# Gated cross-attention followed by routed LoRA feed-forward, in split-precision matmuls

A Trainium2 kernel in raw Bass, and a series of changes to it. Each change is traced through the code, then its result is given.

The kernel normalises `x`, projects it and the context to Q, K and V, and runs 64 attention units: 16 groups of two heads by two batch halves. Operands are split into a high `F32R` part by the scalar engine and a low part by the vector or gpsimd engine, and the PE sums three products per tile. Group 0 and group `G - 1` are unrolled and a `Fori(1, G - 1)` loop on each engine runs the groups between; output tiles are added into `acc` by `add_out`. A gated feed-forward stage with a routed LoRA follows, reusing many SBUF buffers and PSUM banks under new names. All order between engines comes from counting semaphores, most waited on at a count computed from the unit, group or tile number.

## The inputs

The reference program's inputs, by name, type and shape:

~~~text
x: float32 [8, 128, 512]
ctx_4096: float32 [8, 128, 512]
mask_BxSxS2_bk0: bool [8, 128, 128]
g_xattn: float32 [1]
g_ffn: float32 [1]
L0_xattn_position_bias: float32 [32, 128, 128]
L0_xattn_ln_weight: float32 [512]
L0_xattn_w_q: float32 [4096, 512]
L0_xattn_w_k: float32 [4096, 512]
L0_xattn_w_v: float32 [4096, 512]
L0_xattn_w_out: float32 [512, 4096]
L0_ffn_base_W: float32 [512, 512]
L0_ffn_base_b: float32 [512]
L0_ffn_router_W: float32 [15, 512]
L0_ffn_router_b: float32 [15]
L0_ffn_A: float32 [8, 16, 512]
L0_ffn_B: float32 [8, 512, 16]
L0_ffn_expert_map: int32 [15]
~~~

## The kernel

This version passes the check below. Parts that the changes do not touch are left out, as marked.

~~~python
from contextlib import ExitStack
import concourse.bass as bass
from concourse import mybir
F32 = mybir.dt.float32
F32R = mybir.dt.float32r
U8 = mybir.dt.uint8
I32 = mybir.dt.int32
ALU = mybir.AluOpType
ACT = mybir.ActivationFunctionType
AX = mybir.AxisListType
P = 128
B, S, D = 8, 128, 512
H, DH = 32, 128
DC = D // P
HALVES = 2
BH = B // HALVES
TH = BH * S
G = H // 2
UNITS = 4 * G
NR, E, R = 15, 8, 16
ER = E * R
RW = ER + 16
LN_EPS = 1e-5
RMS_EPS = 1e-5
LORA_SCALE = 2.0
MASKED = 2.0 ** 100
def build(nc, x, ctxT, mask, g_xattn, g_ffn, bias, lnw, wqk, wv, wo, baseT, base_b, loraR, router_b,
          lora_B, expert_map, out):
    with ExitStack() as ctx:
        def sb(name, shape, dt=F32):
            return ctx.enter_context(nc.sbuf_tensor(name, shape, dt))
        def psum(name, shape):
            return ctx.enter_context(nc.psum_tensor(name, shape, F32))
        def sem(name):
            return ctx.enter_context(nc.semaphore(name))
        xT_hi, xT_lo = sb("xT_hi", [P, DC, B * S], F32R), sb("xT_lo", [P, DC, B * S], F32R)
        cT_hi, cT_lo = sb("cT_hi", [P, DC, B * S], F32R), sb("cT_lo", [P, DC, B * S], F32R)
        acc = sb("acc", [P, B, D])
        qk_raw = sb("qk_raw", [P, 2, 2, DC, DH])
        qk_hi, qk_lo = sb("qk_hi", [P, 2, 2, DC, DH], F32R), sb("qk_lo", [P, 2, 2, DC, DH], F32R)
# ... lines 41 to 54 left out
        s_sb = sb("s_sb", [P, BH, S])
        p_exp = sb("p_exp", [P, BH, S])
        p_norm = sb("p_norm", [P, BH, S])
        small_a = sb("small_a", [P, TH])
        a_rest = sb("a_rest", [P, TH])
        stage = sb("stage", [P, DC, D])
        row_bc = sb("row_bc", [P, D])
        ident = sb("ident", [P, P])
        valid = sb("valid", [P, B])
# ... lines 64 to 73 left out
        norm_scale = sb("norm_scale", [P, 2, BH])
        mask8 = p_norm.ap().rearrange("p a b -> p (a b)")[:, 0:B * S // 4].bitcast(U8)
        mask8 = mask8.rearrange("p (b k) -> p b k", b=B)
        rb_bc = sb("rb_bc", [P, NR])
        emap = sb("emap", [P, NR], I32)
# ... lines 79 to 87 left out
        chosen = sb("chosen", [P, BH, NR])
        picked = small_s.ap().rearrange("p a b -> p (a b)")[:, 0:BH * E * NR]
        picked = picked.rearrange("p (i e n) -> p i e n", i=BH, e=E)
        we = sb("we", [P, BH, E])
        QP = psum("QP", [P, TH])
        Kb = psum("Kb", [P, TH])
        Vb = psum("Vb", [P, 2, 2 * DH])
        Ob = psum("Ob", [P, D])
        Sb = psum("Sb", [P, BH, 2, S])
        Ab = psum("Ab", [P, BH, 2, S])
        ld_c = [sem(f"ld_c{c}") for c in range(DC)] + [sem("ld_cB")]
        ld_x = [sem(f"ld_x{j}") for j in range(BH)] + [sem("ld_xB")]
        ld_o = sem("ld_o")
        ld_wv = sem("ld_wv")
        ld_qk = [sem("ld_qk0"), sem("ld_qk1")]
        ld_bias = [sem("ld_bias0"), sem("ld_bias1")]
        ld_lnw, ld_mask, ld_gate = sem("ld_lnw"), sem("ld_mask"), sem("ld_gate")
        ld_small, ld_base, ld_lora, ld_loraB = sem("ld_small"), sem("ld_base"), sem("ld_lora"), sem("ld_loraB")
        ld_x2 = [sem("ld_x2A"), sem("ld_x2B")]
        ld_bb = sem("ld_bb")
        stored = [sem("stored0"), sem("stored1")]
        ident_zero, ident_done, consts_done = sem("ident_zero"), sem("ident_done"), sem("consts_done")
# ... lines 110 to 112 left out
        mean_done, scale_done = sem("mean_done"), sem("scale_done")
        centred_done, xn_done, hidden_done = (sem(n) for n in (
            "centred_done", "xn_done", "hidden_done"))
        xt_psum, x_hi_done, x_lo_done = sem("xt_psum"), sem("x_hi_done"), sem("x_lo_done")
        tanh_done, mask_done, valid_done = sem("tanh_done"), sem("mask_done"), sem("valid_done")
# ... lines 118 to 139 left out
        block = ctx.enter_context(nc.Block())
        def reached(eng, s, n):
            if not isinstance(n, int) or n > 0:
                eng.wait_ge(s, n)
        def f32(ap):
            return ap.bitcast(F32)
        def rows(half):
            return slice(half * TH, (half + 1) * TH)
        def tok(j):
            return slice(j * S, (j + 1) * S)
        def out_tiles_before(u, half, p):
            return 2 * (u - p) - 4
        w_base_hi = qk_hi.ap().rearrange("p a b c d -> p (a b c d)").rearrange("p (c n) -> p c n", c=DC)
        w_base_lo = qk_lo.ap().rearrange("p a b c d -> p (a b c d)").rearrange("p (c n) -> p c n", c=DC)
        x_again = [qk_raw.ap().rearrange("p a b c d -> p (a b c d)").rearrange("p (c n) -> p c n", c=DC),
                   stage[:, :, :]]
        y_ring = [v_raw.ap().rearrange("p a b -> p (a b)")[:, 0:D], v_raw.ap().rearrange("p a b -> p (a b)")[:, D:2 * D]]
        xn_at = [small_a[:, :], a_rest[:, :], s_sb.ap().rearrange("p a b -> p (a b)"),
                 p_exp.ap().rearrange("p a b -> p (a b)")]
        w_loraB_hi = V_hi[:, 0:2, :].rearrange("p a b -> p (a b)")
        w_loraB_lo = V_lo[:, 0:2, :].rearrange("p a b -> p (a b)")
        yT_bank = [QP[:, :], Kb[:, :]]
        RL = [Vb.ap().rearrange("p a b -> p (a b)")[:, 0:2 * RW].rearrange("p (i n) -> p i n", i=2),
              Ob[:, 0:2 * RW].rearrange("p (i n) -> p i n", i=2)]
        base_bank = [Sb.ap().rearrange("p a b c -> p (a b c)")[:, 0:D], Sb.ap().rearrange("p a b c -> p (a b c)")[:, D:2 * D],
                     Ab.ap().rearrange("p a b c -> p (a b c)")[:, 0:D], Ab.ap().rearrange("p a b c -> p (a b c)")[:, D:2 * D]]
        xT_bank = 2 * (base_bank[2:] + [Ob[:, :], base_bank[0]])
        xT_bank[7] = base_bank[2]
        V_bank1 = base_bank[1].rearrange("p (a b) -> p a b", a=2)
        late_bank = {2 * UNITS - 7: Vb.ap().rearrange("p a b -> p (a b)"), 2 * UNITS - 5: Vb.ap().rearrange("p a b -> p (a b)"),
                     2 * UNITS - 4: QP[:, :], 2 * UNITS - 3: Kb[:, :], 2 * UNITS - 2: QP[:, :], 2 * UNITS - 1: Kb[:, :]}
        hw = p_norm
        hwT_hi, hwT_lo = Q_hi, Q_lo
        x1b = [s_sb.ap().rearrange("p a b -> p (a b)"), bm.ap().rearrange("p a b -> p (a b)")]
        out_ring = [p_exp.ap().rearrange("p a b -> p (a b)"), bms.ap().rearrange("p a b -> p (a b)")]
        @block.sync
        def _(sp):
            sp.dma_start(v_raw[:, :, :], wv[0, :, :, :]).then_inc(ld_wv, 16)
            for c in range(DC):
                sp.dma_start(stage[:, c, :], ctxT[:, c, rows(0)]).then_inc(ld_c[c], 16)
            for j in range(BH):
                sp.dma_start(acc[:, j, :], x[:, j, :]).then_inc(ld_x[j], 16)
            sp.dma_start(mask8, mask).then_inc(ld_mask, 16)
            sp.dma_start(qk_raw[:, 0, :, :, :], wqk[0, :, :, :, :]).then_inc(ld_qk[0], 16)
            sp.dma_start(row_bc[:, :], lnw.broadcast_to([P, D])).then_inc(ld_lnw, 16)
            sp.dma_start(qk_raw[:, 1, :, :, :], wqk[1, :, :, :, :]).then_inc(ld_qk[1], 16)
            sp.dma_start(bias_sb[:, 0, :], bias[0, :, :]).then_inc(ld_bias[0], 16)
            sp.dma_start(acc[:, BH:B, :], x[:, BH:B, :]).then_inc(ld_x[BH], 16)
            sp.wait_ge(c_lo_done, DC)
            sp.dma_start(stage[:, :, :], ctxT[:, :, rows(1)]).then_inc(ld_c[DC], 16)
            sp.dma_start(bias_sb[:, 1, :], bias[1, :, :]).then_inc(ld_bias[1], 16)
            sp.dma_start(o_raw[:, :, :], wo[0, :, :, :]).then_inc(ld_o, 16)
            sp.dma_start(gate[:, 0:1], g_xattn.broadcast_to([P, 1])).then_inc(ld_gate, 16)
            sp.dma_start(gate[:, 1:2], g_ffn.broadcast_to([P, 1])).then_inc(ld_gate, 16)
            sp.dma_start(rb_bc[:, :], router_b.broadcast_to([P, NR])).then_inc(ld_small, 16)
            sp.dma_start(emap[:, :], expert_map.broadcast_to([P, NR])).then_inc(ld_small, 16)
            def next_group(g):
                sp.wait_ge(qk_lo_done, 2 * g + 1)
                sp.dma_start(qk_raw[:, 0, :, :, :], wqk[2 * g + 2, :, :, :, :]).then_inc(ld_qk[0], 16)
                sp.wait_ge(wv_lo_done, g + 1)
                sp.dma_start(v_raw[:, :, :], wv[g + 1, :, :, :]).then_inc(ld_wv, 16)
                sp.wait_ge(qk_lo_done, 2 * g + 2)
                sp.dma_start(qk_raw[:, 1, :, :, :], wqk[2 * g + 3, :, :, :, :]).then_inc(ld_qk[1], 16)
                sp.wait_ge(bm_done, 4 * g + 3)
                sp.dma_start(bias_sb[:, 0, :], bias[2 * g + 2, :, :]).then_inc(ld_bias[0], 16)
                sp.wait_ge(bm_done, 4 * g + 4)
                sp.dma_start(bias_sb[:, 1, :], bias[2 * g + 3, :, :]).then_inc(ld_bias[1], 16)
                sp.wait_ge(wo_lo_done, g + 1)
                sp.dma_start(o_raw[:, :, :], wo[g + 1, :, :, :]).then_inc(ld_o, 16)
            next_group(0)
            sp.wait_ge(c_lo_done, 2 * DC)
            sp.dma_start(stage[:, :, :], baseT).then_inc(ld_base, 16)
            with sp.Fori(1, G - 1) as g:
                next_group(g)
            sp.wait_ge(xn_done, B)
            sp.dma_start(row_bc[:, :], base_b.broadcast_to([P, D])).then_inc(ld_bb, 16)
            sp.wait_ge(wv_lo_done, G)
            sp.dma_start(v_raw[:, :, 0:RW], loraR).then_inc(ld_lora, 16)
            sp.wait_ge(qk_lo_done, 2 * G)
            sp.dma_start(x_again[0], x[:, 0:BH, :]).then_inc(ld_x2[0], 16)
            sp.wait_ge(wo_lo_done, G)
            sp.dma_start(o_raw[:, 0, :], lora_B).then_inc(ld_loraB, 16)
            sp.wait_ge(f_w_lo, 3)
            sp.dma_start(x_again[1], x[:, BH:B, :]).then_inc(ld_x2[1], 16)
            for j in range(B):
                sp.wait_ge(f_out, j + 1)
                sp.dma_start(out[:, j, :], out_ring[j % 2]).then_inc(stored[j % 2], 16)
            for done in stored:
                sp.wait_ge(done, 16 * (B // 2))
        @block.gpsimd
        def _(pool):
# ... lines 231 to 237 left out
            def split_qk_lo(n, p):
                pool.wait_ge(qk_hi_done, n + 1)
                pool.tensor_tensor(qk_lo[:, p, :, :, :], qk_raw[:, p, :, :, :], f32(qk_hi[:, p, :, :, :]),
                                   ALU.subtract).then_inc(qk_lo_done, 1)
            def split_wv_lo(g):
                pool.wait_ge(wv_hi_done, g + 1)
                pool.tensor_tensor(v_lo[:, :, :], v_raw[:, :, :], f32(v_hi[:, :, :]),
                                   ALU.subtract).then_inc(wv_lo_done, 1)
            def root(h):
                pool.wait_ge(stats_done, 3 * h + 1)
                pool.tensor_tensor(rstd[:, h, :], rstd_in[:, h, :], half_neg[:, :], ALU.pow).then_inc(rstd_done, 1)
                pool.wait_ge(stats_done, 3 * h + 3)
                pool.tensor_tensor(rms_r[:, h, :], rms_in[:, h, :], half_neg[:, :], ALU.pow).then_inc(rms_done, 1)
            def bias_and_mask(g, s):
# ... lines 252 to 258 left out
                pool.tensor_tensor(bm[:, :, :], maskneg[:, half * BH:(half + 1) * BH, :],
                                   one.broadcast_to([P, BH, S]), ALU.add).then_inc(bm_done, 1)
            def step(g, s):
                t, first = 4 * g + s, isinstance(g, int) and g == 0
                if not (first and t < 1):
                    reached(pool, s_done, t - 1)
                    pool.wait_ge(small_s_done, t)
                    pool.wait_ge(bm_done, t)
                    pool.tensor_tensor(bms[:, :, :], bm[:, :, :], small_s[:, :, :], ALU.add).then_inc(bms_done, 1)
                if not (first and t < 2):
                    a_remainder(t - 2, ((s - 2) % 4) // 2, s % 2)
                if s == 3 and not (isinstance(g, int) and g == G - 1):
                    split_qk_lo(2 * g + 2, 0)
                if s == 0 and not first:
                    split_qk_lo(2 * g + 1, 1)
                bias_and_mask(g, s)
                if s == 2 and not (isinstance(g, int) and g == G - 1):
                    split_wv_lo(g + 1)
            def a_remainder(u, half, p):
                reached(pool, a_lo_done, u)
                pool.wait_ge(small_a_done, u + 1)
                pool.wait_ge(a_hi_done, u + 1)
                pool.tensor_tensor(a_rest[:, :], small_a[:, :], f32(A_hi[:, half, p, :]),
                                   ALU.subtract).then_inc(a_rest_done, 1)
            def context_lo(c):
                pool.wait_ge(c_hi_done, DC + c + 1)
                pool.tensor_tensor(cT_lo[:, c, rows(1)], stage[:, c, :], f32(cT_hi[:, c, rows(1)]),
                                   ALU.subtract).then_inc(c_lo_done, 1)
            split_wv_lo(0)
            root(0)
            split_qk_lo(0, 0)
            split_qk_lo(1, 1)
            step(0, 0)
            context_lo(0)
            root(1)
            for c in range(1, DC):
                context_lo(c)
            for s in range(1, 4):
                step(0, s)
            with pool.Fori(1, G - 1) as g:
                for s in range(4):
                    step(g, s)
            for s in range(4):
                step(G - 1, s)
            def bms_last():
                reached(pool, s_done, UNITS - 1)
                pool.wait_ge(small_s_done, UNITS)
                pool.wait_ge(bm_done, UNITS)
                pool.tensor_tensor(bms[:, :, :], bm[:, :, :], small_s[:, :, :], ALU.add).then_inc(bms_done, 1)
            def late_low(n, dst, src, hi):
                pool.wait_ge(f_w_hi, n + 1)
                pool.tensor_tensor(dst, src, f32(hi), ALU.subtract).then_inc(f_w_lo, 1)
            def late_root(h):
                pool.wait_ge(f_stat, h + 1)
                pool.tensor_tensor(rstd[:, h, :], rstd_in[:, h, :], half_neg[:, :], ALU.pow).then_inc(f_rstd, 1)
# ... lines 314 to 322 left out
            for j in range(B):
# ... lines 324 to 327 left out
                if j < 2:
                    pool.wait_ge(exp_done, UNITS)
                    pool.wait_ge(bms_done, UNITS)
                pool.tensor_tensor(x1b[j % 2], acc[:, j, :], row_bc[:, :], ALU.add).then_inc(f_x1b, 1)
        @block.scalar
        def _(act):
            def high(dst, src, done):
                act.activation(dst, src, ACT.Copy).then_inc(done, 1)
            def context_hi(h, c):
                act.wait_ge(ld_c[c if h == 0 else DC], 16)
                high(cT_hi[:, c, rows(h)], stage[:, c, :], c_hi_done)
            def centred(j):
                h, i = j // BH, j % BH
                act.wait_ge(mean_done, h + 1)
                act.activation(acc[:, j, :], acc[:, j, :], ACT.Identity,
                               bias=negmean[:, h, i:i + 1]).then_inc(centred_done, 1)
            def hidden(j):
                h, i = j // BH, j % BH
                act.wait_ge(rstd_done, h + 1)
                act.wait_ge(xn_done, j + 1)
                act.activation(acc[:, j, :], acc[:, j, :], ACT.Identity,
                               scale=rstd[:, h, i:i + 1]).then_inc(hidden_done, 1)
            def x_hi(j):
                act.wait_ge(xt_psum, j + 1)
                high(xT_hi[:, :, tok(j)], xT_bank[j].rearrange("p (c n) -> p c n", c=DC), x_hi_done)
            def split_qk_hi(g, p):
                act.wait_ge(ld_qk[p], 16 * (g + 1))
                reached(act, k_done, 4 * g - 1 + p)
                high(qk_hi[:, p, :, :, :], qk_raw[:, p, :, :, :], qk_hi_done)
            def split_wv_hi(g):
                act.wait_ge(ld_wv, 16 * (g + 1))
                reached(act, v_done, 4 * g)
                high(v_hi[:, :, :], v_raw[:, :, :], wv_hi_done)
            def split_wo_hi(g):
                act.wait_ge(ld_o, 16 * (g + 1))
                reached(act, o_done, 8 * g)
                high(o_hi[:, :, :], o_raw[:, :, :], wo_hi_done)
            def small_scores(u):
                act.wait_ge(scores_done, u + 1)
                reached(act, bms_done, u)
                act.activation(small_s[:, :, :], Sb[:, :, 1, :], ACT.Copy).then_inc(small_s_done, 1)
            def attention_hi(u, half, p):
                act.wait_ge(pv_done, u + 1)
                reached(act, o_done, out_tiles_before(u, half, p))
                high(A_hi[:, half, p, :].rearrange("p (b q) -> p b q", b=BH), Ab[:, :, 0, :], a_hi_done)
                reached(act, a_rest_done, u)
                act.activation(small_a[:, :].rearrange("p (b q) -> p b q", b=BH), Ab[:, :, 1, :],
                               ACT.Copy).then_inc(small_a_done, 1)
            def exponentials(u):
                act.wait_ge(max_done, u + 1)
                reached(act, norm_done, u)
                for i in range(BH):
                    last = act.activation(p_exp[:, i, :], s_sb[:, i, :], ACT.Exp, bias=negmax[:, i:i + 1],
                                          accum_out=rowsum[:, i:i + 1])
                last.then_inc(exp_done, 1)
            def probs_hi(u):
                act.wait_ge(pt_done, u + 1)
                reached(act, pv_done, u)
                high(P_hl[:, :, 0, :], QP[:, :].rearrange("p (b q) -> p b q", b=BH), p_hi_done)
            def v_piece_hi(v, i):
                act.wait_ge(v_done, v + 1)
                if i == 0:
                    reached(act, pv_done, v - 2)
                if i == 2:
                    reached(act, pv_done, v - 2)
                bank = V_bank1 if isinstance(v, int) and v == 1 else Vb[:, :, :]
                high(V_hi[:, 2 * i:2 * i + 2, :], bank, v_hi_done)
            def q_hi(t):
                act.wait_ge(q_done, t + 1)
                reached(act, scores_done, t)
                high(Q_hi[:, :], QP[:, :], q_hi_done)
            def k_hi(t):
                act.wait_ge(k_done, t + 1)
                reached(act, scores_done, t)
                high(K_hl[:, :, 0, :], Kb[:, :].rearrange("p (b k) -> p b k", b=BH), k_hi_done)
            def step(g, s):
                t = 4 * g + s
                first, last = (isinstance(g, int) and g == n for n in (0, G - 1))
                small_scores(t - 1)
                if first and s == 1:
                    q_hi(t)
                    for j in range(BH, B):
                        x_hi(j)
                    exponentials(t - 1)
                else:
                    attention_hi(t - 2, ((s - 2) % 4) // 2, s % 2)
                    exponentials(t - 1)
                    q_hi(t)
                if last and s == 3:
                    feed_forward_hi(0)
                    feed_forward_hi(1)
                k_hi(t)
                if first and s < 3:
                    hidden(BH + 2 * s - 2)
                    hidden(BH + 2 * s - 1)
                if s == 3 and not last:
                    split_qk_hi(g + 1, 0)
                if s == 0:
                    split_qk_hi(g, 1)
                probs_hi(t - 1)
                if not (last and s == 3):
                    v_piece_hi(t + 1, (s + 1) % 4)
                if s == 2:
                    if not last:
                        split_wv_hi(g + 1)
                    split_wo_hi(g)
            def feed_forward_hi(n):
                if n == 0:
                    act.wait_ge(ld_lora, 16)
                    act.wait_ge(v_done, UNITS)
                    high(v_hi[:, :, 0:RW], v_raw[:, :, 0:RW], f_w_hi)
                elif n == 1:
                    act.wait_ge(ld_base, 16)
                    act.wait_ge(k_done, UNITS - 1)
                    high(w_base_hi[:, 0:2, :], stage[:, 0:2, :], f_w_hi)
                elif n == 2:
                    act.wait_ge(k_done, UNITS)
                    high(w_base_hi[:, 2:4, :], stage[:, 2:4, :], f_w_hi)
                else:
                    act.wait_ge(ld_loraB, 16)
                    act.wait_ge(pv_done, UNITS - 2)
                    high(w_loraB_hi, o_raw[:, 0, :], f_w_hi)
            split_wv_hi(0)
            for c in range(DC):
                context_hi(0, c)
            centred(0)
            split_qk_hi(0, 0)
            centred(1)
            v_piece_hi(0, 0)
            centred(2)
            centred(3)
            split_qk_hi(0, 1)
            v_piece_hi(1, 1)
            for j in range(BH):
                x_hi(j)
            hidden(0)
            hidden(1)
            hidden(2)
            k_hi(0)
            for c in range(DC):
                context_hi(1, c)
            q_hi(0)
            hidden(3)
            for j in range(BH, B):
                centred(j)
            for s in range(1, 4):
                step(0, s)
                if s == 1:
                    act.wait_ge(ld_gate, 32)
                    act.activation(tgate[:, :], gate[:, :], ACT.Tanh).then_inc(tanh_done, 1)
            with act.Fori(1, G - 1) as g:
                for s in range(4):
                    step(g, s)
            for s in range(4):
                step(G - 1, s)
            def y_hi(j):
                act.wait_ge(f_yt, j + 1)
                high(xT_hi[:, :, tok(j)], yT_bank[j % 2].rearrange("p (c n) -> p c n", c=DC), f_yhi)
            def route_exp(h):
                act.wait_ge(f_lg, h + 1)
                act.activation(le[:, :, :], lg[:, :, :], ACT.Exp).then_inc(f_exp, 1)
            def hw_hi(h):
                act.wait_ge(f_hwt, h + 1)
                reached(act, f_base, BH * h)
                high(hwT_hi[:, :], Kb[:, :], f_hwhi)
            small_scores(UNITS - 1)
            attention_hi(UNITS - 2, 1, 0)
# ... lines 495 to 508 left out
        def _(dve):
            def low(dst, src, hi, done):
                dve.tensor_tensor(dst, src, f32(hi), ALU.subtract).then_inc(done, 1)
            def context_lo(c):
                dve.wait_ge(c_hi_done, c + 1)
                low(cT_lo[:, c, rows(0)], stage[:, c, :], cT_hi[:, c, rows(0)], c_lo_done)
            def layernorm_stats(h):
                for i in range(BH):
                    dve.wait_ge(ld_x[i if h == 0 else BH], 16)
                    dve.bn_stats(bn6[:, h, i, :], acc[:, BH * h + i, :]).then_inc(bn_done, 1)
                for i in range(BH):
                    dve.wait_ge(bn_done, 2 * BH * h + i + 1)
                    dve.bn_aggr(mv[:, h, i, :], bn6[:, h, i, :]).then_inc(bn_done, 1)
                dve.wait_ge(bn_done, 2 * BH * (h + 1))
                dve.tensor_scalar(rstd_in[:, h, :], mv[:, h, :, 1], LN_EPS, None, ALU.add).then_inc(stats_done, 1)
                dve.tensor_scalar(negmean[:, h, :], mv[:, h, :, 0], -1.0, None, ALU.mult).then_inc(mean_done, 1)
            def rms_stats(h):
                dve.wait_ge(rstd_done, h + 1)
                dve.tensor_tensor(rms_in[:, h, :], mv[:, h, :, 1], rstd[:, h, :], ALU.mult).then_inc(ms_done, 1)
                dve.wait_ge(ms_done, h + 1)
                dve.tensor_tensor(rms_in[:, h, :], rms_in[:, h, :], rstd[:, h, :], ALU.mult).then_inc(stats_done, 1)
                dve.wait_ge(stats_done, 3 * h + 2)
                dve.tensor_scalar(rms_in[:, h, :], rms_in[:, h, :], RMS_EPS, None, ALU.add).then_inc(stats_done, 1)
            def norm_scales(h):
                dve.wait_ge(rms_done, h + 1)
                dve.tensor_tensor(norm_scale[:, h, :], rstd[:, h, :], rms_r[:, h, :], ALU.mult).then_inc(scale_done, 1)
            def normed(j):
# ... lines 536 to 541 left out
                if j >= BH:
                    dve.wait_ge(xt_psum, j - BH + 1)
                dve.scalar_tensor_tensor(out=xn_at[j % BH], in0=acc[:, j, :], scalar=norm_scale[:, h, i:i + 1],
                                         in1=row_bc[:, :], op0=ALU.mult, op1=ALU.mult).then_inc(xn_done, 1)
            def x_lo(j):
                dve.wait_ge(x_hi_done, j + 1)
                low(xT_lo[:, :, tok(j)], xT_bank[j].rearrange("p (c n) -> p c n", c=DC),
                    xT_hi[:, :, tok(j)], x_lo_done)
            def mask_valid():
                dve.wait_ge(ld_mask, 16)
                dve.tensor_reduce(valid[:, :], mask8, AX.X, ALU.max).then_inc(valid_done, 1)
            def mask_negative():
                dve.tensor_scalar(maskneg[:, :, :], mask8, 1.0, MASKED, ALU.subtract, ALU.mult).then_inc(mask_done, 1)
            def scores(u):
                reached(dve, exp_done, u)
                dve.wait_ge(bms_done, u + 1)
                dve.tensor_tensor(s_sb[:, :, :], Sb[:, :, 0, :], bms[:, :, :], ALU.add).then_inc(s_done, 1)
                dve.wait_ge(s_done, u + 1)
                dve.tensor_reduce(negmax[:, :], s_sb[:, :, :], AX.X, ALU.max, negate=True).then_inc(max_done, 1)
            def attention_lo(u, half, p):
                dve.wait_ge(a_rest_done, u + 1)
                dve.tensor_tensor(A_lo[:, half, p, :].rearrange("p (b q) -> p b q", b=BH), Ab[:, :, 0, :],
                                  a_rest[:, :].rearrange("p (b q) -> p b q", b=BH), ALU.add).then_inc(a_lo_done, 1)
            def normalise(u, half):
                dve.wait_ge(exp_done, u + 1)
                dve.reciprocal(rinv[:, :], rowsum[:, :]).then_inc(rinv_done, 1)
                dve.wait_ge(rinv_done, u + 1)
                dve.tensor_tensor(rscale[:, :], rinv[:, :], valid[:, half * BH:(half + 1) * BH],
                                  ALU.mult).then_inc(rscale_done, 1)
                dve.wait_ge(rscale_done, u + 1)
                reached(dve, pt_done, u)
                scale = rscale[:, :].rearrange("p (b o) -> p b o", o=1).broadcast_to([P, BH, S])
                dve.tensor_tensor(p_norm[:, :, :], p_exp[:, :, :], scale, ALU.mult).then_inc(norm_done, 1)
            def probs_lo(u):
                dve.wait_ge(p_hi_done, u + 1)
                low(P_hl[:, :, 1, :], QP[:, :].rearrange("p (b q) -> p b q", b=BH), P_hl[:, :, 0, :], p_lo_done)
            def v_piece_lo(v, i):
                dve.wait_ge(v_hi_done, v + 1)
                bank = V_bank1 if isinstance(v, int) and v == 1 else Vb[:, :, :]
                low(V_lo[:, 2 * i:2 * i + 2, :], bank, V_hi[:, 2 * i:2 * i + 2, :], v_lo_done)
            def add_out(n, j):
                dve.wait_ge(o_done, n + 1)
                bank = late_bank.get(n, Ob[:, :]) if isinstance(n, int) else Ob[:, :]
                dve.tensor_tensor(acc[:, j, :], bank, acc[:, j, :], ALU.add).then_inc(acc_done, 1)
            def q_lo(t):
                dve.wait_ge(q_hi_done, t + 1)
                low(Q_lo[:, :], QP[:, :], Q_hi[:, :], q_lo_done)
            def k_lo(t):
                dve.wait_ge(k_hi_done, t + 1)
                low(K_hl[:, :, 1, :], Kb[:, :].rearrange("p (b k) -> p b k", b=BH), K_hl[:, :, 0, :], k_lo_done)
            def split_wo_lo(g):
                dve.wait_ge(wo_hi_done, g + 1)
                low(o_lo[:, :, :], o_raw[:, :, :], o_hi[:, :, :], wo_lo_done)
            def step(g, s):
                t = 4 * g + s
                first, last = (isinstance(g, int) and g == n for n in (0, G - 1))
                if first and s == 3:
                    dve.wait_ge(hidden_done, B)
                if s == 3:
                    split_wo_lo(g)
                if first and s == 1:
                    x_lo(4)
                    dve.wait_ge(xt_psum, 7)
                scores(t - 1)
                if not (first and t < 2):
                    attention_lo(t - 2, ((s - 2) % 4) // 2, s % 2)
                if first and s == 1:
                    q_lo(t)
                    x_lo(5)
                    x_lo(6)
                    x_lo(7)
                normalise(t - 1, ((s - 1) % 4) // 2)
                if not (first and s == 1):
                    q_lo(t)
                if last and s == 3:
                    return
                k_lo(t)
                o, j = t - 3, 2 * ((s - 3) % 4)
                if not (first and t < 3):
                    add_out(2 * o, j)
                probs_lo(t - 1)
                v_piece_lo(t + 1, (s + 1) % 4)
                if not (first and t < 3):
                    add_out(2 * o + 1, j + 1)
            for c in range(DC):
                context_lo(c)
            layernorm_stats(0)
            mask_valid()
            rms_stats(0)
            mask_negative()
            norm_scales(0)
            v_piece_lo(0, 0)
            for j in range(BH):
                normed(j)
            v_piece_lo(1, 1)
            for j in range(BH):
                x_lo(j)
            layernorm_stats(1)
            k_lo(0)
            q_lo(0)
            rms_stats(1)
            norm_scales(1)
            for j in range(BH, B):
                normed(j)
            for s in range(1, 4):
                step(0, s)
            with dve.Fori(1, G - 1) as g:
                for s in range(4):
                    step(g, s)
            for s in range(4):
                step(G - 1, s)
            chained = [0]
            def tick(ins):
                chained[0] += 1
                ins.then_inc(f_chain, 1)
                dve.wait_ge(f_chain, chained[0])
            def x1(j):
                h, i = j // BH, j % BH
                dve.wait_ge(acc_done, 2 * UNITS - B + j + 1)
                if i == 0:
                    dve.wait_ge(ld_x2[h], 16)
                    dve.wait_ge(tanh_done, 1)
                dve.scalar_tensor_tensor(out=acc[:, j, :], in0=acc[:, j, :], scalar=tgate[:, 0:1],
                                         in1=x_again[h][:, i, :], op0=ALU.mult, op1=ALU.add).then_inc(f_x1, 1)
                dve.wait_ge(f_x1, j + 1)
                tick(dve.bn_stats(bn6[:, h, i, :], acc[:, j, :]))
                tick(dve.bn_aggr(mv[:, h, i, :], bn6[:, h, i, :]))
            def ffn_rstd_in(h):
                dve.tensor_scalar(rstd_in[:, h, :], mv[:, h, :, 1], LN_EPS, None, ALU.add).then_inc(f_stat, 1)
            def y(j):
# ... lines 672 to 676 left out
                reached(dve, f_yt, j - 1)
                dve.tensor_scalar(y_ring[j % 2], acc[:, j, :], mv[:, h, i, 0:1], rstd[:, h, i:i + 1],
                                  ALU.subtract, ALU.mult).then_inc(f_y, 1)
            def y_lo(j):
                dve.wait_ge(f_yhi, j + 1)
                low(xT_lo[:, :, tok(j)], yT_bank[j % 2].rearrange("p (c n) -> p c n", c=DC),
                    xT_hi[:, :, tok(j)], f_ylo)
            def router_constants():
# ... lines 685 to 691 left out
                tick(ins)
                dve.wait_ge(ld_bb, 16)
                dve.wait_ge(tanh_done, 1)
                dve.tensor_scalar(row_bc[:, :], row_bc[:, :], tgate[:, 1:2], None, ALU.mult).then_inc(f_tb, 1)
            def route(h):
                for k in range(2):
                    dve.wait_ge(f_rl, 2 * h + k + 1)
                    bc = rb_bc[:, :].rearrange("p (a n) -> p a n", a=1).broadcast_to([P, 2, NR])
                    tick(dve.tensor_tensor(lg[:, 2 * k:2 * k + 2, :], RL[k][:, :, ER:ER + NR], bc, ALU.add))
                tick(dve.tensor_reduce(lmax[:, :], lg[:, :, :], AX.X, ALU.max))
                top = lmax[:, :].rearrange("p (b o) -> p b o", o=1).broadcast_to([P, BH, NR])
                dve.tensor_tensor(lg[:, :, :], lg[:, :, :], top, ALU.subtract).then_inc(f_lg, 1)
                dve.wait_ge(f_exp, h + 1)
                tick(dve.tensor_reduce(lsum[:, :], le[:, :, :], AX.X, ALU.add))
                tick(dve.reciprocal(lrec[:, :], lsum[:, :]))
                inv = lrec[:, :].rearrange("p (b o) -> p b o", o=1).broadcast_to([P, BH, NR])
                tick(dve.tensor_tensor(probs[:, :, :], le[:, :, :], inv, ALU.mult))
                for i in range(BH):
# ... lines 710 to 714 left out
                tick(dve.tensor_tensor(chosen[:, :, :], probs[:, :, :], rest[:, :, :], ALU.subtract))
                sel = chosen[:, :, :].rearrange("p i (a n) -> p i a n", a=1).broadcast_to([P, BH, E, NR])
                one = onehot[:, :, :].rearrange("p (a e) n -> p a e n", a=1).broadcast_to([P, BH, E, NR])
                tick(dve.tensor_tensor(picked[:, :, :, :], sel, one, ALU.mult))
                tick(dve.tensor_reduce(we[:, :, :], picked[:, :, :, :], AX.X, ALU.add))
                reached(dve, f_hwt, h)
                dve.wait_ge(pt_done, UNITS)
                for i in range(BH):
                    w = we[:, i, :].rearrange("p (e o) -> p e o", o=1).broadcast_to([P, E, R])
                    ins = dve.tensor_tensor(hw[:, i, :].rearrange("p (e r) -> p e r", e=E),
                                            RL[i // 2][:, i % 2, 0:ER].rearrange("p (e r) -> p e r", e=E), w, ALU.mult)
                ins.then_inc(f_hw, 1)
            def hw_lo(h):
                dve.wait_ge(f_hwhi, h + 1)
                low(hwT_lo[:, :], Kb[:, :], hwT_hi[:, :], f_hwlo)
            def result(j):
                dve.wait_ge(f_base, j + 1)
                dve.wait_ge(f_x1b, j + 1)
                reached(dve, stored[j % 2], 16 * (j // 2))
                dve.scalar_tensor_tensor(out=out_ring[j % 2], in0=base_bank[j % BH], scalar=tgate[:, 1:2],
                                         in1=x1b[j % 2], op0=ALU.mult, op1=ALU.add).then_inc(f_out, 1)
# ... lines 736 to 740 left out
            x1(1)
            k_lo(UNITS - 1)
            x1(2)
            probs_lo(UNITS - 2)
# ... lines 745 to 788 left out
        def _(pe):
            def product(dst, w_hi, w_lo, m_hi, m_lo, start, stop):
                pe.matmul(dst, w_lo, m_hi, start=start, stop=False)
                pe.matmul(dst, w_hi, m_lo, start=False, stop=False)
                return pe.matmul(dst, w_hi, m_hi, start=False, stop=stop)
            def x_transpose(j):
                pe.wait_ge(xn_done, j + 1)
                if j >= BH:
                    pe.wait_ge(x_lo_done, 5 if j == 7 else j - BH + 1)
# ... lines 798 to 801 left out
            def project(bank, p, which, source_hi, source_lo, half, done):
                for c in range(DC):
                    last = product(bank, qk_hi[:, p, which, c, :], qk_lo[:, p, which, c, :],
                                   source_hi[:, c, rows(half)], source_lo[:, c, rows(half)], c == 0, c == DC - 1)
                last.then_inc(done, 1)
            def v_piece(v, g, i):
                in_other = isinstance(v, int) and v == 1
                if not in_other:
                    reached(pe, v_lo_done, v)
                bank = V_bank1 if in_other else Vb[:, :, :]
                if i == 0:
                    pe.wait_ge(wv_lo_done, g + 1)
# ... lines 814 to 819 left out
            def out_tile(n, g, j):
                bank = late_bank.get(n, Ob[:, :]) if isinstance(n, int) else Ob[:, :]
                if isinstance(n, int) and n > 2 * UNITS - 8:
                    pe.wait_ge(acc_done, n - 1)
# ... lines 824 to 834 left out
            def transpose_probs(u):
                pe.wait_ge(norm_done, u + 1)
                for b in range(BH):
                    last = pe.transpose(QP[:, tok(b)], p_norm[:, b, :], ident[:, :])
                last.then_inc(pt_done, 1)
            def scores(u):
                pe.wait_ge(q_lo_done, u + 1)
                pe.wait_ge(k_lo_done, u + 1)
                reached(pe, s_done, u)
                reached(pe, small_s_done, u)
                for b in range(BH):
                    pe.matmul(Sb[:, b, :, :], Q_hi[:, tok(b)], K_hl[:, b, :, :], start=True, stop=False)
                    last = pe.matmul(Sb[:, b, 0, :], Q_lo[:, tok(b)], K_hl[:, b, 0, :], start=False, stop=True)
                last.then_inc(scores_done, 1)
# ... lines 849 to 858 left out
            def q_of(t, g, s):
                if s < 2:
                    pe.wait_ge(qk_lo_done, 2 * g + s % 2 + 1)
                reached(pe, p_lo_done, t - 1)
                project(QP[:, :], s % 2, 0, xT_hi, xT_lo, s // 2, q_done)
            def k_of(t, g, s):
                if s < 2:
                    pe.wait_ge(qk_lo_done, 2 * g + s % 2 + 1)
                reached(pe, k_lo_done, t)
                project(Kb[:, :], s % 2, 1, cT_hi, cT_lo, s // 2, k_done)
            def step(g, s):
                t = 4 * g + s
                first, last = (isinstance(g, int) and g == n for n in (0, G - 1))
                final = last and s == 3
                if first and s == 1:
                    k_of(t, g, s)
                    scores(0)
                q_of(t, g, s)
                if final:
                    pe.wait_ge(v_lo_done, UNITS)
                    for j in range(BH):
                        out_tile(2 * UNITS - 8 + j, g, j)
                if not (first and s == 1):
                    k_of(t, g, s)
                o, j = t - 3, 2 * ((s - 3) % 4)
                og = g if s == 3 else g - 1
                outs = not final and not (first and t < 3)
                if outs:
                    out_tile(2 * o, og, j)
                if first and s == 1:
                    for n in range(BH, B):
                        x_transpose(n)
                    pe.wait_ge(c_lo_done, 2 * DC)
                if not final:
                    v_piece(t + 1, g + (s == 3), (s + 1) % 4)
                pe.wait_ge(q_lo_done, t + 1)
                transpose_probs(t - 1)
                if outs:
                    out_tile(2 * o + 1, og, j + 1)
                scores(t)
                u_half, u_p = ((s - 1) % 4) // 2, (s - 1) % 2
                u_g4 = 4 * (g if s > 0 else g - 1)
                apply_probs(t - 1, u_half, u_p, u_g4 + 2 * u_half + 2)
# ... lines 902 to 999 left out
_INPUTS = ["x", "ctxT", "mask", "g_xattn", "g_ffn", "bias", "lnw", "wqk", "wv", "wo", "baseT", "base_b",
           "loraR", "router_b", "lora_B", "expert_map"]
def kernel(x, ctx_4096, mask_BxSxS2_bk0, g_xattn, g_ffn, L0_xattn_position_bias, L0_xattn_ln_weight,
# ... lines 1003 to 1007 left out
    def by_chunk(w):
        return np.asarray(w).reshape(-1, DC, P).transpose(2, 1, 0)
    def heads(w, n):
        return np.asarray(w).reshape(H // n, n * DH, DC, P).transpose(0, 3, 2, 1)
# ... lines 1012 to 1032 left out
    args = [nc.dram_tensor(n, given[n].shape, mybir.dt.from_np(given[n].dtype), kind="ExternalInput").ap()
            for n in _INPUTS]
    args.append(nc.dram_tensor("out", (P, B, D), F32, kind="ExternalOutput").ap())
# ... lines 1036 to 1039 left out
~~~

## The check

Each version is built for the chip and then run in the instruction-level simulator with its race detector on. The run must end, and the outputs must be finite and agree with the reference within bounds. A version can fail by a data race (a PSUM bank conflict among them), a semaphore race, a deadlock, NaN or inf, wrong values, a read of memory that it has not written, or a refusal by the build. The simulator fills memory that was never written with NaN and refuses most reads of bytes that still belong to an earlier tile.

## Change 1, to the kernel above

~~~diff
--- before.py
+++ after.py
@@ -183,8 +183,9 @@
             sp.dma_start(qk_raw[:, 0, :, :, :], wqk[0, :, :, :, :]).then_inc(ld_qk[0], 16)
             sp.dma_start(row_bc[:, :], lnw.broadcast_to([P, D])).then_inc(ld_lnw, 16)
             sp.dma_start(qk_raw[:, 1, :, :, :], wqk[1, :, :, :, :]).then_inc(ld_qk[1], 16)
+            sp.dma_start(acc[:, BH:B, :], x[:, BH:B, :]).then_inc(ld_x[BH], 16)
+            sp.dma_start(mask8, mask).then_inc(ld_mask, 16)
             sp.dma_start(bias_sb[:, 0, :], bias[0, :, :]).then_inc(ld_bias[0], 16)
-            sp.dma_start(acc[:, BH:B, :], x[:, BH:B, :]).then_inc(ld_x[BH], 16)
             sp.wait_ge(c_lo_done, DC)
             sp.dma_start(stage[:, :, :], ctxT[:, :, rows(1)]).then_inc(ld_c[DC], 16)
             sp.dma_start(bias_sb[:, 1, :], bias[1, :, :]).then_inc(ld_bias[1], 16)
@@ -284,7 +285,6 @@
                 pool.wait_ge(c_hi_done, DC + c + 1)
                 pool.tensor_tensor(cT_lo[:, c, rows(1)], stage[:, c, :], f32(cT_hi[:, c, rows(1)]),
                                    ALU.subtract).then_inc(c_lo_done, 1)
-            split_wv_lo(0)
             root(0)
             split_qk_lo(0, 0)
             split_qk_lo(1, 1)
~~~

The change moves the second-half `acc` load ahead of the first bias load, adds a `mask8` load after it while the earlier one stays, and removes `split_wv_lo(0)` from the gpsimd block's prologue. Two things are to be checked: whether a wait for 16 on `ld_mask` leaves no load into `mask8` outstanding, and whether `wv_lo_done` still reaches each count that its waiters need.

`mask8` is a view of 1,024 bytes per partition of `p_norm`. The SP block now issues `sp.dma_start(mask8, mask).then_inc(ld_mask, 16)` twice, with four other loads between and no wait before `sp.wait_ge(c_lo_done, DC)` further down. The second load starts with the first one's completion unobserved, and both write the same bytes.

The Trainium skill (DMA: Bandwidth & Descriptors) states that a later DMA on a queue may finish its write before an earlier one, and that two DMAs in flight on one semaphore mix their per-engine increments. `dve.wait_ge(ld_mask, 16)` can pass on both loads' increments from eight engines while the other eight have delivered nothing. The two writes of `p_norm` race.

`wv_lo_done` breaks too. The first remaining call, `split_wv_lo(1)`, needs `wv_hi_done` 2, hence `ld_wv` 32, whose load sits in `next_group(0)` behind a wait for `wv_lo_done` 1. That circle is met second: both mask loads are issued before SP's first wait.

Verdict: it fails with a data race.

Result: the version failed with a data race.

~~~text
RaceCondition: Single-core race (core 0)
WRITE(p_norm) without proper synchronization with prior op WRITE(p_norm) that updates ld_mask to 16, but this WRITE only waited on ld_mask >= 0. Both are SDMA packets (numbered per (queue, engine) ring, over the whole run, in the order their producers registered them): prior is packets on HWDGE queue of SP (qSPDynamicHW) engines 0,1,2,3,4,5,6,7,8,9,10,11,12,13,14,15 (#9 on engine 0); current is packets on HWDGE queue of SP (qSPDynamicHW) engines 0,1,2,3,4,5,6,7,8,9,10,11,12,13,14,15 (#14 on engine 0): same ring (engine 0), but no packet from #9 up to (not including) #14 carries DMB or WB, and  [cut]
[cut]
~~~

## Change 2, to the kernel above

~~~diff
--- before.py
+++ after.py
@@ -290,9 +290,10 @@
             split_qk_lo(1, 1)
             step(0, 0)
             context_lo(0)
+            context_lo(1)
             root(1)
-            for c in range(1, DC):
-                context_lo(c)
+            context_lo(2)
+            context_lo(3)
             for s in range(1, 4):
                 step(0, s)
             with pool.Fori(1, G - 1) as g:
@@ -417,9 +418,6 @@
                     feed_forward_hi(0)
                     feed_forward_hi(1)
                 k_hi(t)
-                if first and s < 3:
-                    hidden(BH + 2 * s - 2)
-                    hidden(BH + 2 * s - 1)
                 if s == 3 and not last:
                     split_qk_hi(g + 1, 0)
                 if s == 0:
@@ -460,19 +458,17 @@
             v_piece_hi(1, 1)
             for j in range(BH):
                 x_hi(j)
-            hidden(0)
-            hidden(1)
-            hidden(2)
             k_hi(0)
             for c in range(DC):
                 context_hi(1, c)
             q_hi(0)
-            hidden(3)
             for j in range(BH, B):
                 centred(j)
             for s in range(1, 4):
                 step(0, s)
                 if s == 1:
+                    for j in range(B):
+                        hidden(j)
                     act.wait_ge(ld_gate, 32)
                     act.activation(tgate[:, :], gate[:, :], ACT.Tanh).then_inc(tanh_done, 1)
             with act.Fori(1, G - 1) as g:
@@ -600,14 +596,14 @@
                 if s == 3:
                     split_wo_lo(g)
                 if first and s == 1:
+                    q_lo(t)
                     x_lo(4)
+                    x_lo(5)
                     dve.wait_ge(xt_psum, 7)
                 scores(t - 1)
                 if not (first and t < 2):
                     attention_lo(t - 2, ((s - 2) % 4) // 2, s % 2)
                 if first and s == 1:
-                    q_lo(t)
-                    x_lo(5)
                     x_lo(6)
                     x_lo(7)
                 normalise(t - 1, ((s - 1) % 4) // 2)
@@ -636,8 +632,8 @@
             v_piece_lo(1, 1)
             for j in range(BH):
                 x_lo(j)
+            k_lo(0)
             layernorm_stats(1)
-            k_lo(0)
             q_lo(0)
             rms_stats(1)
             norm_scales(1)
~~~

The change gathers all `hidden` calls after `step(0, 1)`, moves `q_lo(1)` and `x_lo(5)` ahead of `scores(0)`, and advances `context_lo(1)` and `k_lo(0)`. Two things are to be checked: whether every `hidden` write to `acc` follows its `normed` read and precedes the first `add_out`, and whether the new orders on the scalar, vector and gpsimd engines leave no cycle of waits.

`hidden(j)` waits for `xn_done` j + 1, which `normed(j)` raises when its read of `acc[:, j, :]` is finished. All eight calls now follow `step(0, 1)` on the scalar engine and bring `hidden_done` to 8. The first `add_out` is in the vector engine's `step(0, 3)`, behind `dve.wait_ge(hidden_done, B)`, so both sides of each write are ordered.

The scalar engine reaches those calls without vector work later than `step(0, 1)`; the last that it needs are `max_done` 1, then `norm_done` 1 by way of `pt_done`. `normed(7)` lies earlier still, and the wait for 8 lies two steps later.

`q_lo(1)` needs `q_hi(1)`, which waits for `scores_done` 1; the PE issues `scores(0)` before `q_of`. `x_hi(5)` precedes `exponentials(0)`. `k_hi(0)` precedes the `centred(4)` to `centred(7)` calls that need `layernorm_stats(1)`. `context_lo(1)` needs `context_hi(1, 1)`, while `rms_stats(1)`, which consumes `root(1)`, follows `q_lo(0)` and hence `q_hi(0)`, itself behind every `context_hi(1, c)`. No wait closes on itself.

Verdict: it passes the check.

Result: the version passed the check.

## Change 3, to the kernel above

~~~diff
--- before.py
+++ after.py
@@ -290,9 +290,10 @@
             split_qk_lo(1, 1)
             step(0, 0)
             context_lo(0)
+            context_lo(1)
             root(1)
-            for c in range(1, DC):
-                context_lo(c)
+            context_lo(2)
+            context_lo(3)
             for s in range(1, 4):
                 step(0, s)
             with pool.Fori(1, G - 1) as g:
~~~

The change makes the gpsimd engine run `context_lo(1)` before `root(1)` instead of after it, with the remaining two chunks unrolled behind it. Two things are to be checked: whether the `context_hi` call that `context_lo(1)` awaits can finish without anything that `root(1)` releases, and whether `c_lo_done` still reaches `2 * DC` only after every read of `stage` that it guards.

`context_lo(1)` on gpsimd waits for `c_hi_done` 6, which `context_hi(1, 1)` supplies. `root(1)` releases `rstd_done` 2 and `rms_done` 2, awaited by `rms_stats(1)`, `norm_scales(1)` and `hidden(4)` onward. On the scalar engine, `hidden(0)` to `hidden(2)` precede `context_hi(1, 1)` but need `rstd_done` 1 and `xn_done` up to 3, neither of which needs `root(1)`. On the vector engine `rms_stats(1)` follows `q_lo(0)`, which waits for `q_hi(0)`, and the scalar engine issues `q_hi(0)` after all four `context_hi(1, c)`. The chunk is therefore delivered before anything consumes `root(1)`, and delaying `root(1)` behind it closes no circle.

The vector engine's four `context_lo` calls raise `c_lo_done` to 4. SP then loads `rows(1)` into `stage`, and only after that load can `c_hi_done` pass 4, so no gpsimd increment counts toward the first 4. The calls 0, 1, 2 and 3 each still run once on gpsimd, each after the scalar engine's read of its chunk. A count of `2 * DC`, which is 8, still means every guarded read of `stage` has finished before `baseT` replaces it.

Verdict: it passes the check.

Result: the version passed the check.
